# A change to a kernel

A Trainium2 kernel in raw Bass. Each change is traced through the code before it is run; then its result is given, and at the end why.

## The inputs

From the reference program:

~~~python
kernel_name = 'mk_lm_tower_d1_tok_ids1024_r4_fa41df'
~~~

The reference program's inputs, by name, type and shape:

~~~text
x: int32 [16, 256]
L0_tok_emb: float32 [8000, 256]
L0_tok_w_q: float32 [256, 256]
L0_tok_w_k: float32 [256, 256]
L0_tok_w_v: float32 [256, 256]
L0_tok_pos_enc: float32 [512, 256]
L0_attn_ln_w: float32 [256]
L0_attn_ln_b: float32 [256]
L0_attn_in_proj_w: float32 [1288, 256]
L0_attn_conv_w: float32 [768, 4]
L0_attn_conv_b: float32 [768]
L0_attn_dt_bias: float32 [8]
L0_attn_A_log: float32 [8]
L0_attn_D: float32 [8]
L0_attn_norm_w: float32 [512]
L0_attn_out_proj_w: float32 [256, 512]
L0_ffn_w_router: float32 [256, 8]
L0_ffn_w1: float32 [8, 256, 1024]
L0_ffn_w2: float32 [8, 1024, 256]
L0_ffn_bias: float32 [1, 1, 256]
~~~

## The kernel

This version passes the check below. Parts that the changes do not touch are left out, as marked.

~~~python
import concourse.bass as bass
from concourse import mybir
from contextlib import ExitStack
F32 = mybir.dt.float32
F32R = mybir.dt.float32r
BF16 = mybir.dt.bfloat16
I32 = mybir.dt.int32
U32 = mybir.dt.uint32
ALU = mybir.AluOpType
ACT = mybir.ActivationFunctionType
AX = mybir.AxisListType
P = 128
EPS = 1e-5
LOG_TERMS = [2 * c for c in (0.1401222997817208, 0.13999570405708373, 0.20010849539480854, 0.333332065661304)]
class Turn:
    def __init__(self, reg, shift=0):
        self.reg, self.shift = reg, shift
    def value(self, factor, rest):
        return self.reg * factor + (self.shift * factor + rest)
class Signal:
    def __init__(self, sem, steps=1, credit=0):
        self.sem, self.steps, self.credit = sem, steps, credit
    def __getitem__(self, p):
        return self.sem
    def now(self, r, p, step=None):
        step = self.steps if step is None else step
        return r.value(2 * self.steps, self.credit - 2 * self.steps + p * self.steps + step)
# ... lines 28 to 35 left out
    def now(self, r, p):
        return r.value(self.per_turn, self.credit)
# ... lines 38 to 40 left out
class Chain:
    def __init__(self, eng, sem, links, r=None, p=0, times=2):
        self.eng, self.sem, self.links, self.count = eng, sem, links, 0
        self.r, self.p, self.times = r, p, times
    def mark(self, ins):
        self.count += 1
        ins.then_inc(self.sem, 1)
        return self.count
    def wait(self, count=None):
        self.eng.wait_ge(self.sem, self.value(self.count if count is None else count))
# ... lines 51 to 54 left out
    def close(self):
        assert self.count == self.links, self.count
# ... lines 57 to 69 left out
def lm_block(nc, tokens, emb, w_qT, w_kT, w_v, pos_encT, ln_w, ln_b, in_wT, conv_w, conv_b, dt_bias, A_log,
# ... lines 71 to 73 left out
    VOCAB, DM = emb.shape
    KD = DM // P
    L = 2 * P
    NB = T // L
    PAIRS = NB // 2
    DI = out_wT.shape[0]
    NH = dt_bias.shape[1]
    HD = DI // NH
    KI = DI // P
    NS = P
    CC = DI + 2 * NS
    MC = CC // P
    TAPS = conv_w.shape[2]
    NE = w_router.shape[2]
    FF = w1.shape[1]
# ... lines 89 to 94 left out
    ROW = slots_dram.shape[1]
    C_W0, C_E0, C_TOK = DM, DM + 2, DM + 3
    assert (L, KD, MC, NS, TAPS) == (256, 2, 6, 128, 4) and NH * P == 1024 and NE == 8 and HD * NH == 4 * P
    FRONT_LINKS, BACK_LINKS, RESIDUAL_LINKS, ROUTING_LINKS, MOE_LINKS, N_EARLY, N_SMALL = 29, 4, 4, 14, 4, 2, 10
    with ExitStack() as ctx:
        def sb(name, shape, dt=F32, c=ctx):
            return c.enter_context(nc.sbuf_tensor(name, shape, dt))
        def sem(name):
            return ctx.enter_context(nc.semaphore(name))
# ... lines 104 to 107 left out
        ident = sb("ident", [P, P])
# ... lines 109 to 119 left out
        fb = lambda name, shape, dt=F32: sb(name, shape, dt, first)
# ... lines 121 to 144 left out
        dskip = fb("dskip", [P, NH])
# ... lines 146 to 155 left out
        def shared(later, *sooner):
            with ExitStack() as own:
                one = [sb(f"{later[0]}{p}", later[1], later[2], own) for p in range(2)]
            sets = [[fb(f"{name}{p}", shape) for name, shape in sooner] for p in range(2)]
# ... lines 160 to 166 left out
        xc = pair("xc", [P, MC, L])
        sz = pair("sz", [P, KD, DI])
        xs = pair("xs", [P, KD, DI])
        xdt = pair("xdt", [P, KD, DI])
        seg_hi, seg = shared(("seg_hi", [P, KD, NH, P], F32R), ("seg", [P, KD, NH, P]))
# ... lines 172 to 177 stand in the diff
        rows = pair("rows", [P, KD, ROW])
        v2T = pair("v2T", [P, KD, L])
        nmax = pair("nmax", [P, KD]); rsum = pair("rsum", [P, KD]); rinv = pair("rinv", [P, KD])
        stats = pair("stats", [P, KD, 6]); mv = pair("mv", [P, KD, 2])
        lnv = pair("lnv", [P, 2, KD]); lnr = pair("lnr", [P, 2, KD]); lnm = pair("lnm", [P, KD])
        hu_s = pair("hu_s", [P, KD]); shift = pair("shift", [P, 2, KD])
# ... lines 184 to 187 left out
        ea = pair("ea", [P, NH]); edec = pair("edec", [P, NH])
# ... lines 189 to 216 left out
        second.close()
        bank = [[ctx.enter_context(nc.psum_tensor(f"bank{p}{i}", [P, 512], F32)) for i in range(4)]
# ... lines 219 to 227 left out
        hold.counts = {nc.vector.engine: sem("dve_held"), nc.gpsimd.engine: sem("pool_held")}
        s_clamped = sem("s_clamped")
        s_below = sem("s_below")
        s_masks = sem("s_masks")
# ... lines 232 to 237 stand in the diff
        s_dump = sem("s_dump")
        idx_ready = signal("idx_ready", 1, 2)
        gathered = dma_signal("gathered", 16 * KD, 16 * KD)
        xT_psum = signal("xT_psum"); xT_ready = signal("xT_ready")
# ... lines 242 to 251 left out
        z_psum = signal("z_psum", 2); sz_ready = signal("sz_ready", 2)
        btg_psum = signal("btg_psum"); bs_ready = signal("bs_ready"); gm_ready = signal("gm_ready")
        xs_psum = signal("xs_psum", 2); xs_ready = signal("xs_ready", 2); xdt_ready = signal("xdt_ready", 2)
        seg_psum = signal("seg_psum", 4); decay_ready = signal("decay_ready", 4)
        edec_ready = signal("edec_ready"); xdec_ready = signal("xdec_ready")
        m_ready = [signal(f"m{c}_ready") for c in range(KD)]; skip_ready = signal("skip_ready", 2)
        yd_psum = signal("yd_psum", 2); yo_psum = signal("yo_psum")
        y_ready = signal("y_ready", 2); ss_ready = signal("ss_ready")
# ... lines 260 to 297 left out
        CHUNK = 2 * KD * FF // CHUNKS
# ... lines 299 to 302 left out
        def bc(ap, shape):
            return ap.to_broadcast(shape)
        GROUPS = (2, 0, 1)
        XBC_BANK, Z_BANK, SEG_BANK = (2, 0, 3), (2, 0), (1, 3, 0, 2)
# ... lines 307 to 313 stand in the diff
        x_bank = bank[1][0:2]
        y_bank = bank[1][2:4]
        block = ctx.enter_context(nc.Block(no_gpsimd_drain=True))
        @block.sync
        def _(sp):
# ... lines 319 to 327 left out
            small = [
                (lnw[:, :], ln_w), (lnb[:, :], ln_b), (alog[:, :], bc(A_log, [P, NH])), (nw[:, :], norm_w),
# ... lines 330 to 339 left out
            sp.dma_start(slots_dram.rearrange("(n p) c -> p n c", p=P),
                         zero_row[:, :].unsqueeze(1).to_broadcast([P, NSLOT // P, ROW])).then_inc(s_fill, 16)
            sp.dma_start(out[T:T + CAP, :].rearrange("(j p) n -> p j n", p=P),
                         zero_row[:, 0:DM].unsqueeze(1).to_broadcast([P, JS, DM])).then_inc(s_dump, 16)
# ... lines 344 to 390 left out
        def _(pool):
# ... lines 392 to 454 left out
            def norm_roots(r, p):
# ... lines 456 to 461 left out
                g.tensor_scalar(hu_s[p][:, :], lnr[p][:, 0, :], 1.0, 1.0, ALU.mult, ALU.add).then_inc(hu_coef[p], 1)
            def segment_inputs(r, p, c):
                pool.wait_ge(a_ready[p], a_ready.now(r, p))
                for part, a_part in ((seg_hi, a_hi), (seg_lo, a_lo)):
                    ins = g.tensor_tensor(part[p][:, c, :, :], bc(tri[:, :].unsqueeze(1), [P, NH, P]),
                                          bc(a_part[p][:, c, :].unsqueeze(2).bitcast(F32), [P, NH, P]), ALU.mult)
                ins.then_inc(seg_in[p], 1)
            def decayed_x(r, p):
                pool.wait_ge(edec_ready[p], edec_ready.now(r, p))
                pool.wait_ge(xdt_ready[p], xdt_ready.now(r, p, 1))
                g.tensor_tensor(xdec[p][:, :].rearrange("p (h d) -> p h d", h=NH),
                                xdt[p][:, 0, :].rearrange("p (h d) -> p h d", h=NH),
                                bc(edec[p][:, :].unsqueeze(2), [P, NH, HD]), ALU.mult).then_inc(xdec_ready[p], 1)
            def skip_x(r, p, c):
                pool.wait_ge(xs_ready[p], xs_ready.now(r, p, c + 1))
# ... lines 477 to 482 stand in the diff
            def second_root(r, p):
                pool.wait_ge(lv2_ready[p], lv2_ready.now(r, p))
                g.tensor_tensor(lr2[p][:, :], lv2[p][:, :], neg_half[:, 0:KD], ALU.pow).then_inc(lr2_ready[p], 1)
                pool.wait_ge(lr2_ready[p], lr2_ready.now(r, p))
                g.tensor_tensor(nm2[p][:, :], lm2[p][:, :], lr2[p][:, :], ALU.mult).then_inc(nm2_ready[p], 1)
            def with_bias(r, p):
                pool.wait_ge(hb_stored[p], hb_stored.before(r, p))
                pool.wait_ge(h2_ready[p], h2_ready.now(r, p))
                g.tensor_tensor(hb[p][:, :, :], h2[p][:, :, :], bc(bias_b[:, :].unsqueeze(1), [P, KD, DM]),
                                ALU.add).then_inc(hb_ready[p], 1)
            def describe_rows(t, p):
                hold(pool, tok_next[p], tok_next.now(t, p, 0))
                hold(pool, ohs_ready[p], ohs_ready.now(t, p))
                g.tensor_copy(rows[p][:, :, C_TOK].bitcast(I32), tok_iota[:, :])
                g.tensor_copy(rows[p][:, :, C_E0], topf[p][:, :, 0])
                g.tensor_tensor(rows[p][:, :, C_W0:C_W0 + 2], top[p][:, :, 0:2],
                                bc(linv[p][:, :].unsqueeze(2), [P, KD, 2]), ALU.mult).then_inc(row_info[p], 1)
                g.tensor_tensor(tok_iota[:, :], tok_iota[:, :], tok_step[:, :], ALU.add).then_inc(tok_next[p], 1)
            def scatter_rows(t, p):
# ... lines 502 to 504 left out
                for c in range(KD):
                    for k in range(2):
                        g.indirect_dma_start(
                            slots_dram, bass.IndirectOffsetOnAxis(ap=slot[p][:, 2 * c + k:2 * c + k + 1], axis=0),
                            rows[p][:, c, :], None, bounds_check=NSLOT - 1, oob_is_err=False)\
                            .then_inc(scattered[p], 16)
            def free_rows(t, p):
                pool.wait_ge(scattered[p], scattered.now(t, p))
                pool.sem_inc(rows_free[p], 1)
            def half(p, f, b, t, nf, final=False):
# ... lines 515 to 528 stand in the diff
                        describe_rows(t, p)
                    scatter_rows(t, p)
                    return
                if b:
                    decayed_x(b, q)
                norm_roots(f, p)
# ... lines 535 to 542 stand in the diff
                    scale_w_out()
                if t:
# ... lines 545 to 550 stand in the diff
                if b:
                    gated_root(b, q)
                segment_inputs(f, p, 0)
                if t:
                    free_rows(t, p)
                    with_bias(t, p)
                if b:
                    second_root(b, q)
# ... lines 559 to 566 left out
            def add_rows(n, q, j):
                hold(pool, ye_ready, n * JS + (2 + j + 1 - JS))
                g.indirect_dma_start(out, bass.IndirectOffsetOnAxis(ap=tok_slot[q][:, j:j + 1], axis=0),
                                     ye[q][:, j, :], None, compute_op=ALU.add).then_inc(added, 16)
# ... lines 571 to 601 left out
        def _(act):
            sc = nc.scalar
            act.wait_ge(s_wqk, 1)
            sc.activation(wqk[:, :, :].rearrange("p k n -> p (k n)"), bank[0][0][:, :], ACT.Copy,
                          scale=float(DM) ** -0.5).then_inc(s_wqk, 1)
            def copy(dst, src, signal_, func=ACT.Copy, **kw):
                sc.activation(dst, src, func, **kw).then_inc(signal_, 1)
# ... lines 609 to 619 left out
            def normed(r, p):
                act.wait_ge(hu_coef[p], hu_coef.now(r, p))
                for c in range(KD):
                    ins = sc.activation(hn[p][:, c, :], bank[p][0][:, c * DM:(c + 1) * DM], ACT.Identity,
                                        scale=lnr[p][:, 1, c:c + 1], bias=shift[p][:, 1, c:c + 1])
                ins.then_inc(hn_ready[p], 1)
            def norm_2(t, p):
                act.wait_ge(nm2_ready[p], nm2_ready.now(t, p))
                act.wait_ge(rows_free[p], rows_free.before(t, p))
                for c in range(KD):
                    ins = sc.activation(rows[p][:, c, 0:DM], h2[p][:, c, :], ACT.Identity,
                                        scale=lr2[p][:, c:c + 1], bias=nm2[p][:, c:c + 1])
                ins.then_inc(v2_ready[p], 1)
            def residuals(r, p):
                for c in range(KD):
                    ins = sc.activation(hu[p][:, c, :], bank[p][0][:, c * DM:(c + 1) * DM], ACT.Identity,
                                        scale=hu_s[p][:, c:c + 1], bias=shift[p][:, 0, c:c + 1])
                ins.then_inc(hu_ready[p], 1)
            def mixer_input(r, p):
                act.wait_ge(hnT_psum[p], hnT_psum.now(r, p))
                for dst in (hT_hi, hT):
                    for k in range(KD):
                        ins = sc.activation(dst[p][:, k, :], bank[p][1][:, k * L:(k + 1) * L], ACT.Identity,
                                            scale=lnw[:, k:k + 1], bias=lnb[:, k:k + 1])
# ... lines 644 to 649 left out
            def last_tap(r, p, i):
                j = GROUPS[i]
                act.wait_ge(xbc_psum[p], xbc_psum.now(r, p, i + 1))
                for h in range(2):
                    m = 2 * j + h
                    ins = sc.activation(xc[p][:, m, :], bank[p][XBC_BANK[i]][:, h * L:(h + 1) * L], ACT.Identity,
                                        scale=cw[:, m, TAPS - 1:TAPS], bias=cb[:, m:m + 1])
                ins.then_inc(tap_ready[p], 1)
            def silu_conv(r, p, i):
                j = GROUPS[i]
                act.wait_ge(conv_done[p], conv_done.now(r, p, i + 1))
                both = flat(xc[p][:, 2 * j:2 * j + 2, :])
                copy(both, both, xc_ready[p], ACT.Silu)
# ... lines 663 to 665 left out
            def state_copy(r, p):
                act.wait_ge(btg_psum[p], btg_psum.now(r, p))
                sc.activation(across[p][:, :], bank[1 - p][3][:, 0:P], ACT.Copy)
                copy(ea[p][:, :], bank[1 - p][3][:, 3 * P:3 * P + NH], bs_ready[p])
            def carry_exp(r, p):
                act.wait_ge(bs_ready[p], bs_ready.now(r, p))
                sc.activation(ea[p][:, :], ea[p][:, :], ACT.Exp)
            def state_inputs(r, p):
                act.wait_ge(btg_psum[p], btg_psum.now(r, p))
                sc.activation(across[p][:, :], bank[p][3][:, 0:P], ACT.Copy)
                copy(ea[p][:, :], bank[p][3][:, 3 * P:3 * P + NH], bs_ready[p], ACT.Exp)
            def decay(r, p, i):
                act.wait_ge(seg_psum[p], seg_psum.now(r, p, i + 1))
                c, half_ = i // 2, i % 2
                copy(seg[p][:, c, 4 * half_:4 * half_ + 4, :].rearrange("p h l -> p (h l)"),
                     bank[p][SEG_BANK[i]][:, :], decay_ready[p], ACT.Exp)
# ... lines 682 to 690 stand in the diff
            def square(r, p, c):
                act.wait_ge(y_ready[p], y_ready.now(r, p, c + 1))
                ins = sc.activation(sz[p][:, c, :], y[p][:, c, :], ACT.Square, accum_out=ss[p][:, c:c + 1])
                if c == KD - 1:
                    ins.then_inc(ss_ready[p], 1)
            def squares(r, p):
                act.wait_ge(y_ready[p], y_ready.now(r, p))
                for c in range(KD):
                    square(r, p, c)
            def transposed_y(r, p, c):
                act.wait_ge(yT_psum[p], yT_psum.now(r, p, c + 1))
                copy(flat(yT[p][:, c, :, :]), bank[p][YT_BANK[c]][:, :], yT_ready[p])
            def transposed_rows(t, p):
                act.wait_ge(v2T_psum[p], v2T_psum.now(t, p))
                copy(flat(v2T[p][:, :, :]), bank[p][2][:, :], v2T_ready[p])
            def router_exp(t, p):
                act.wait_ge(lg_ready[p], lg_ready.now(t, p))
                copy(flat(le[p][:, :, :]), flat(lg[p][:, :, :]), le_ready[p], ACT.Exp)
            def half(p, f, b, t, nf, final=False):
                q = 1 - p
                if b and not f:
                    silu_conv(b, q, 0)
# ... lines 713 to 734 stand in the diff
                    silu_conv(b, q, 0)
                if f:
                    query_side(f, p)
                if b:
                    silu_conv(b, q, 1)
                    silu_z(b, q, 0)
                    silu_z(b, q, 1)
                    silu_conv(b, q, 2)
                if f:
                    score_exps(f, p)
                if f and not b:
                    act.wait_ge(s_small, 16 * N_SMALL)
                    sc.activation(neg_a[:, :], alog[:, :], ACT.Exp).then_inc(s_nega, 1)
# ... lines 748 to 793 left out
            def experts(r, last):
                for g in range(2 * NG):
# ... lines 796 to 805 left out
                    if last and g == 2 * NG - 2:
                        for j in (2, 3):
                            act.wait_ge(ye_ready, 2 + JS * (NE - 1) + j)
                            act.wait_ge(y_psum, Y0 + JS * (NE - 1) + j + 1)
                            sc.activation(ye[1][:, j, :], y_bank[j % 2][:, 0:DM], ACT.Copy,
                                          scale=w_slot[1][:, j:j + 1]).then_inc(ye_ready, 1)
# ... lines 812 to 814 left out
            sc.activation(xe_hi[0][:, 1, :], x_bank[1][:, :], ACT.Copy).then_inc(first_high, 1)
            run_experts(sc.Fori, experts)
        @block.vector
        def _(dve):
# ... lines 819 to 826 left out
            prep.wait()
            prep.mark(vc.tensor_tensor(tok_neg[:, :], tok_neg[:, :], tok_all[:, 0:N_TILES], ALU.add))
            prep.wait()
# ... lines 830 to 835 left out
            def embedded(r, p):
                dve.wait_ge(xT_psum[p], xT_psum.now(r, p))
                vc.scalar_tensor_tensor(out=flat(xT[p][:, :, :]), in0=bank[p][3][:, :], scalar=float(DM) ** 0.5,
                                        in1=flat(posT[:, :, :]), op0=ALU.mult, op1=ALU.add).then_inc(xT_ready[p], 1)
            dve.wait_ge(s_early, 16 * N_EARLY)
            embedded(Turn(1), 0)
            def half(p, f, b, t, nf, final=False):
                front = Chain(dve, front_chain, FRONT_LINKS, f, p)
                back = Chain(dve, back_chain, BACK_LINKS, b, 1 - p)
                routing = Chain(dve, routing_chain, ROUTING_LINKS, t, p)
                def norm_stats(ch, p, src, st6, mean_var):
                    for c in range(KD):
                        last = ch.mark(vc.bn_stats(st6[:, c, :], src[:, c, :]))
                    hold(dve, ch.sem, ch.value(last))
                    for c in range(KD):
                        last = ch.mark(vc.bn_aggr(mean_var[:, c, :], st6[:, c, :]))
                    ch.wait()
# ... lines 853 to 856 left out
                def scale_v(r, p):
                    dve.wait_ge(probs_ready[p], probs_ready.now(r, p))
                    front.mark(vc.reciprocal(rinv[p][:, :], rsum[p][:, :]))
                    front.wait()
                    dve.wait_ge(v_psum[p], v_psum.now(r, p))
                    vc.tensor_tensor(v[p][:, :, :], bank[p][2][:, :].rearrange("p (c d) -> p c d", c=KD),
                                     bc(rinv[p][:, :].unsqueeze(2), [P, KD, DM]), ALU.mult).then_inc(v_ready[p], 1)
# ... lines 864 to 874 left out
                def dt_in(r, p):
                    dve.wait_ge(dt_psum[p], dt_psum.now(r, p))
                    vc.tensor_tensor(dty[p][:, :, :], bank[p][1][:, 0:KD * NH].rearrange("p (c h) -> p c h", c=KD),
                                     bc(dtb[:, :].unsqueeze(1), [P, KD, NH]), ALU.add).then_inc(dty_ready[p], 1)
                def softplus(r, p, n):
# ... lines 880 to 884 left out
                    elif n <= terms + 8:
                        front.wait(softplus.last)
# ... lines 887 to 913 left out
                def conv(r, p, i):
# ... lines 915 to 917 left out
                    for back in range(1, TAPS):
                        for h in range(2):
                            m = 2 * j + h
                            if done[h]:
                                front.wait(done[h])
# ... lines 923 to 941 left out
                def mask_scores(r, p, where):
                    dve.wait_ge(bs_ready[p], bs_ready.now(r, p))
                    vc.tensor_tensor(gm[p][:, :, :], bank[where][3][:, P:3 * P].rearrange("p (c l) -> p c l", c=KD),
                                     bc(tri[:, :].unsqueeze(1), [P, KD, P]), ALU.mult).then_inc(gm_ready[p], 1)
                def times_dt_early(r, p, c):
                    dve.wait_ge(xs_psum[p], xs_psum.now(r, p, c + 1))
                    vc.tensor_tensor(heads(xdt[p][:, c, :]), heads(bank[(p, 1 - p)[c]][2][:, :]),
                                     bc(dt_[p][:, c, :].unsqueeze(2), [P, NH, HD]), ALU.mult).then_inc(xdt_ready[p], 1)
                def times_dt(r, p, c):
                    dve.wait_ge(xs_ready[p], xs_ready.now(r, p, c + 1))
                    vc.tensor_tensor(heads(xdt[p][:, c, :]), heads(bank[p][XS_BANK[c]][:, :]),
                                     bc(dt_[p][:, c, :].unsqueeze(2), [P, NH, HD]), ALU.mult).then_inc(xdt_ready[p], 1)
                def decay_scores(r, p, c):
                    dve.wait_ge(decay_ready[p], decay_ready.now(r, p, 2 * c + 2))
                    dve.wait_ge(edec_ready[p], edec_ready.now(r, p))
                    dve.wait_ge(gm_ready[p], gm_ready.now(r, p))
                    vc.tensor_tensor(seg[p][:, c, :, :], seg[p][:, c, :, :], bc(gm[p][:, c, :].unsqueeze(1), [P, NH, P]),
                                     ALU.mult).then_inc(m_ready[c][p], 1)
                def gated(r, p, c, last):
                    dve.wait_ge(sz_ready[p], sz_ready.now(r, p, c + 1))
                    back.wait(last)
                    vc.tensor_tensor(y[p][:, c, :], y[p][:, c, :], sz[p][:, c, :], ALU.mult).then_inc(y_ready[p], 1)
                def first_y(r, p):
                    dve.wait_ge(yd_psum[p], yd_psum.now(r, p, 1))
                    dve.wait_ge(skip_ready[p], skip_ready.now(r, p, 1))
                    own = back.mark(vc.tensor_tensor(y[p][:, 0, :], bank[p][YD_BANK[0]][:, :], xs[p][:, 0, :], ALU.add))
                    gated(r, p, 0, own)
                def carried_y(r, p):
                    dve.wait_ge(yo_psum[p], yo_psum.now(r, p))
                    carried_y.last = back.mark(vc.tensor_tensor(heads(y[p][:, 1, :]), heads(bank[p][3][:, :]),
                                                                bc(ea[p][:, :].unsqueeze(2), [P, NH, HD]), ALU.mult))
                def second_y(r, p):
                    back.wait(carried_y.last)
                    dve.wait_ge(skip_ready[p], skip_ready.now(r, p, 2))
                    back.mark(vc.tensor_tensor(y[p][:, 1, :], y[p][:, 1, :], xs[p][:, 1, :], ALU.add))
                    back.wait()
# ... lines 978 to 983 stand in the diff
                        .then_inc(msq_ready[p], 1)
                def residual_sum(r, p, where):
                    dve.wait_ge(out_psum[p], out_psum.now(r, p))
                    dve.wait_ge(rms_ready[p], rms_ready.now(r, p))
                    dve.wait_ge(hu_ready[p], hu_ready.now(r, p))
                    for c in range(KD):
                        ins = vc.scalar_tensor_tensor(out=h2[p][:, c, :], in0=bank[where][0][:, c * DM:(c + 1) * DM],
                                                      scalar=rms[p][:, c:c + 1], in1=hu[p][:, c, :],
                                                      op0=ALU.mult, op1=ALU.add)
                    ins.then_inc(h2_ready[p], 1)
                def residual_norm(r, p):
                    own = Chain(dve, residual_chain, RESIDUAL_LINKS, r, p)
                    hold(dve, h2_ready[p], h2_ready.now(r, p))
                    norm_stats(own, p, h2[p], stats2[p], mv2[p])
                    vc.tensor_scalar(lm2[p][:, :], mv2[p][:, :, 0], -1.0, None, ALU.mult)
                    vc.tensor_scalar(lv2[p][:, :], mv2[p][:, :, 1], EPS, None, ALU.add).then_inc(lv2_ready[p], 1)
                    own.close()
                def residual(r, p, where):
                    residual_sum(r, p, where)
                    residual_norm(r, p)
                def router_in(t, p):
# ... lines 1005 to 1007 left out
                    routing.wait()
                    vc.tensor_tensor(lg[p][:, :, :], logits, bc(lmax[p][:, :].unsqueeze(2), [P, KD, NE]), ALU.add)\
                        .then_inc(lg_ready[p], 1)
                def router_top(t, p):
                    dve.wait_ge(le_ready[p], le_ready.now(t, p))
                    summed = routing.mark(vc.tensor_reduce(lsum[p][:, :], le[p][:, :, :], AX.X, ALU.add))
                    for c in range(KD):
                        last = routing.mark(vc.max(top[p][:, c, :], le[p][:, c, :]))
                    routing.wait(summed)
                    routing.mark(vc.reciprocal(linv[p][:, :], lsum[p][:, :]))
                    hold(dve, routing.sem, routing.value(last))
                    for c in range(KD):
                        routing.mark(vc.max_index(topi[p][:, c, :], top[p][:, c, :], le[p][:, c, :]))
                    routing.wait()
                    routing.mark(vc.tensor_copy(topf[p][:, :, :], topi[p][:, :, 0:2]))
                    routing.wait()
# ... lines 1024 to 1026 left out
                    routing.wait()
                    vc.tensor_tensor(ohs[p][:, :, :], oh[p][:, :, 0, :], oh[p][:, :, 1, :], ALU.add)\
                        .then_inc(ohs_ready[p], 1)
                def slots_of(t, p):
                    dve.wait_ge(pos_psum[p], pos_psum.now(t, p))
                    dve.wait_ge(slot_ready[p], slot_ready.before(t, p))
                    vc.tensor_tensor(ohp[p][:, :, :, :], oh[p][:, :, :, :],
                                     bc(bank[p][3][:, CHOICES:CHOICES + KD * NE].rearrange("p (c e) -> p c e", c=KD)
                                        .unsqueeze(2), [P, KD, 2, NE]), ALU.mult).then_inc(pos_taken[p], 1)
# ... lines 1036 to 1038 left out
                    routing.wait(summed)
# ... lines 1040 to 1042 left out
                    routing.wait(kept)
# ... lines 1044 to 1046 left out
                    routing.wait(placed)
                    vc.tensor_scalar(slot[p][:, :], sl[p][:, :], float(NSLOT), None, ALU.add).then_inc(slot_ready[p], 1)
                def describe_rows(t, p):
                    dve.wait_ge(tok_next[1 - p], tok_next.now(t, 1 - p))
                    dve.wait_ge(ohs_ready[p], ohs_ready.now(t, p))
                    vc.tensor_copy(rows[p][:, :, C_TOK].bitcast(I32), tok_iota[:, :])
                    vc.tensor_copy(rows[p][:, :, C_E0], topf[p][:, :, 0])
                    vc.tensor_tensor(rows[p][:, :, C_W0:C_W0 + 2], top[p][:, :, 0:2],
                                     bc(linv[p][:, :].unsqueeze(2), [P, KD, 2]), ALU.mult).then_inc(row_info[p], 1)
                def with_bias(r, p):
                    dve.wait_ge(hb_stored[p], hb_stored.before(r, p))
                    vc.tensor_tensor(hb[p][:, :, :], h2[p][:, :, :], bc(bias_b[:, :].unsqueeze(1), [P, KD, DM]),
                                     ALU.add).then_inc(hb_ready[p], 1)
                def count_choices(p):
                    for c in range(KD):
                        routing.mark(vc.tensor_tensor(oh_sum[:, :], oh_sum[:, :], ohs[p][:, c, :], ALU.add))
# ... lines 1063 to 1087 stand in the diff
                    query_max(f, p)
                if b:
                    mask_scores(b, q, q)
                if f:
                    scale_v(f, p)
                if b:
                    times_dt(b, q, 0)
                    decay_scores(b, q, 0)
                if f:
                    norm_1(f, p)
                if f and not b:
                    dve.wait_ge(s_small, 16 * N_SMALL)
                    dve.wait_ge(s_nega, 1)
                    prep.mark(vc.tensor_scalar(neg_a[:, :], neg_a[:, :], -1.0, None, ALU.mult))
                    prep.wait()
# ... lines 1103 to 1151 left out
            prep.wait()
            for m in range(CHUNKS // 2):
                dve.wait_ge(w_high, m + 1)
                at = slice(m * CHUNK, (m + 1) * CHUNK)
# ... lines 1156 to 1161 left out
            def experts(r, last):
                def slot_infos(e, q):
# ... lines 1164 to 1169 left out
                    ch.wait()
                    ch.mark(vc.tensor_tensor(wd[q][:, :], wd[q][:, :], is_first[q][:, :], ALU.mult))
                    ch.wait()
# ... lines 1173 to 1176 left out
                    ch.wait()
# ... lines 1178 to 1243 left out
        def _(pe):
            te = nc.tensor
            def keep_clock(spare, times):
                for _ in range(times):
                    te.matmul(bank[spare][1][:, 0:P], ident[:, :], ident[:, :], start=True, stop=True)
# ... lines 1249 to 1264 left out
            def half(p, f, b, t, nf, final=False):
# ... lines 1266 to 1334 left out
                def state_inputs(r, p, where):
# ... lines 1336 to 1339 left out
                    te.matmul(bank[where][3][:, 0:P], xc[p][:, KI, 0:P], xc[p][:, KI + 1, P:2 * P], start=True, stop=True)
                    for c in range(KD):
                        te.matmul(bank[where][3][:, (c + 1) * P:(c + 2) * P], xc[p][:, KI, c * P:(c + 1) * P],
                                  xc[p][:, KI + 1, c * P:(c + 1) * P], start=True, stop=True)
                    te.matmul(bank[where][3][:, 3 * P:3 * P + NH], tri[:, :], a_[p][:, 1, :], start=True, stop=True)\
                        .then_inc(btg_psum[p], 1)
                def segment_sums(r, p, i):
                    c, half = i // 2, i % 2
                    pe.wait_ge(seg_in[p], seg_in.now(r, p, c + 1))
                    if i == 1:
                        pe.wait_ge(conv_done[p], conv_done.now(r, p, 3))
                        pe.wait_ge(bs_ready[p], bs_ready.now(r, p))
                        pe.wait_ge(gm_ready[p], gm_ready.now(r, p))
# ... lines 1353 to 1359 stand in the diff
                                        part[p][:, c, 4 * half:4 * half + 4, :].rearrange("p h l -> p (h l)"),
                                        start=part is seg_hi, stop=part is seg_lo)
                    ins.then_inc(seg_psum[p], 1)
                def x_to_rows(r, p, c, where=None):
                    if c == 0:
                        pe.wait_ge(sz_ready[p], sz_ready.now(r, p, 1))
                        pe.wait_ge(xc_ready[p], xc_ready.now(r, p))
                    elif where is None:
                        pe.wait_ge(decay_ready[p], decay_ready.now(r, p, 1))
                    transposes(p if where is None else where, XS_BANK[c] if where is None else 2, [xc[p][:, m, c * P:(c + 1) * P] for m in range(KI)])\
                        .then_inc(xs_psum[p], 1)
                def across_chunks(r, p):
                    pe.wait_ge(decay_ready[p], decay_ready.now(r, p, 2))
                    pe.wait_ge(bs_ready[p], bs_ready.now(r, p))
                    pe.wait_ge(xdec_ready[p], xdec_ready.now(r, p))
                    te.matmul(bank[p][3][:, :], across[p][:, :], xdec[p][:, :], start=True, stop=True)\
                        .then_inc(yo_psum[p], 1)
# ... lines 1377 to 1400 stand in the diff
                    for c in range(KD):
                        project_rows(r, p, c, p)
                def to_v2T(t, p):
                    pe.wait_ge(v2_ready[p], v2_ready.now(t, p))
                    if f:
                        pe.wait_ge(v_ready[p], v_ready.now(f, p))
                    transposes(p, 2, [rows[p][:, c, k * P:(k + 1) * P] for k in range(KD) for c in range(KD)])\
                        .then_inc(v2T_psum[p], 1)
                def route(t, p):
                    pe.wait_ge(v2T_ready[p], v2T_ready.now(t, p))
                    for c in range(KD):
                        for k in range(KD):
                            ins = te.matmul(bank[p][3][:, c * NE:(c + 1) * NE], v2T[p][:, k, c * P:(c + 1) * P],
                                            wr[:, k, :], start=(k == 0), stop=(k == KD - 1))
                    ins.then_inc(logit_psum[p], 1)
                def choices_before(t, p):
                    pe.wait_ge(ohs_ready[p], ohs_ready.now(t, p))
                    for c in range(KD):
                        dst = bank[p][3][:, CHOICES + c * NE:CHOICES + (c + 1) * NE]
                        te.matmul(dst, before_b[:, :], ohs[p][:, c, :], start=True, stop=False)
                        for cc in range(c):
                            te.matmul(dst, ones_b[:, :], ohs[p][:, cc, :], start=False, stop=False)
                        ins = te.matmul(dst, ones_b[:, :], oh_sum[:, :], start=False, stop=True)
                    ins.then_inc(pos_psum[p], 1)
                q = 1 - p
                if b and not f:
# ... lines 1427 to 1451 stand in the diff
                    keep_clock(p, LAST["v2T"])
                    to_v2T(t, p)
                    choices_before(t, q)
                    keep_clock(p, LAST["route"])
                    route(t, p)
                    keep_clock(p, LAST["choices"])
                    choices_before(t, p)
                    return
                if not b:
                    keep_clock(q, FILL["t"])
# ... lines 1462 to 1482 left out
                if t:
                    to_v2T(t, p)
                if b:
                    x_to_rows(b, q, 1)
# ... lines 1487 to 1489 left out
                if b:
                    segment_sums(b, q, 3)
                    across_chunks(b, q)
                    own_chunk(b, q, 0)
                if not b:
                    keep_clock(q, FILL["hT"])
                if f:
                    to_hT(f, p)
                if b:
# ... lines 1499 to 1510 stand in the diff
                        pe.wait_ge(yT_ready[q], yT_ready.now(b, q, 1))
                    to_xT(nf, q)
                if f:
                    project_channels(f, p, 1)
                if b:
# ... lines 1516 to 1522 stand in the diff
            pe.wait_ge(s_wqk, 2)
            pe.wait_ge(s_early, 16 * N_EARLY)
            pe.wait_ge(s_below, 1)
            run_batches(te.Fori, half, PAIRS)
            keep_clock(0, 38)
            pe.wait_ge(part_done, 1)
            pe.sem_inc(y_psum, Y0)
            def three(out_, hi, lo, rhi, rlo, first_, last_):
                te.matmul(out_, hi, rhi, start=first_, stop=False)
                te.matmul(out_, hi, rlo, start=False, stop=False)
                return te.matmul(out_, lo, rhi, start=False, stop=last_)
            def experts(r, last):
                def turn_x(g):
                    q, half_ = g // NG % 2, g % NG
                    loaded = xe_loaded[half_]
                    pe.wait_ge(loaded[q], loaded.now(Turn(r, g // (2 * NG)), q))
# ... lines 1539 to 1544 left out
                def first_product(g):
# ... lines 1546 to 1548 left out
                    for m in range(KF):
                        i = KF * g + m
                        pe.wait_ge(hhi_ready, r * PER_TURN + (i + 1 - PER_TURN))
                        for k in range(KD):
                            at = slice(k * FF + m * P, k * FF + (m + 1) * P)
# ... lines 1554 to 1556 left out
                def second_product(g):
                    q = g // NG
                    pe.wait_ge(w2_split, r * 2 + (q - 1))
                    for j in range(4):
                        pe.wait_ge(ye_ready, r * (2 * JS) + (4 * g + j + 1 - 2 * JS))
                        for m in range(KF):
                            if j == 0:
                                pe.wait_ge(hlo_ready, r * PER_TURN + (2 + KF * g + m + 1 - PER_TURN))
                            at = slice(m * DM, (m + 1) * DM)
# ... lines 1566 to 1628 left out
~~~

## The check

Each version is built for the chip and then run in the instruction-level simulator with its race detector on. The run must end, and the outputs must be finite and agree with the reference within bounds. A version can fail by a data race, a semaphore race, a deadlock, NaN or inf, wrong values, a read of memory that it has not written, or a refusal by the build. The simulator fills memory that was never written with NaN and refuses most reads of bytes that still belong to an earlier tile.

## Change 1, to the kernel above

~~~diff
--- before.py
+++ after.py
@@ -172,6 +172,7 @@
         seg_lo, y, yT = shared(("seg_lo", [P, KD, NH, P], F32R), ("y", [P, KD, DI]), ("yT", [P, KD, KI, P]))
         gm = pair("gm", [P, KD, P])
         across = pair("across", [P, P])
+        skip_diag = fb("skip_diag", [P, KI, P])
         xdec = pair("xdec", [P, DI])
         h2 = pair("h2", [P, KD, DM])
         hb = pair("hb", [P, KD, DM])
@@ -232,6 +233,7 @@
         s_mask0 = sem("s_mask0")
         s_prep = sem("s_prep")
         s_nega = sem("s_nega")
+        s_diag = sem("s_diag")
         s_wqk = sem("s_wqk")
         s_template = sem("s_template")
         s_fill = sem("s_fill")
@@ -307,7 +309,7 @@
         CHOICES = KD * NE
         XS_BANK, YD_BANK, YT_BANK = (2, 1), (1, 0), (3, 1)
         FILL = dict(t=4, scores=4, attend=5, hT=18, dt=8)
-        DRAIN = dict(state=2, out=2)
+        DRAIN = dict(rows=2, seg2=3, state=1)
         LAST = dict(v2T=10, route=2, choices=9)
         PER_TURN = 2 * NG * KF
         h_bank = bank[0]
@@ -477,6 +479,11 @@
                 g.tensor_tensor(xs[p][:, c, :].rearrange("p (h d) -> p h d", h=NH),
                                 xs[p][:, c, :].rearrange("p (h d) -> p h d", h=NH),
                                 bc(dskip[:, :].unsqueeze(2), [P, NH, HD]), ALU.mult).then_inc(skip_ready[p], 1)
+            def skip_matrices():
+                g.tensor_tensor(skip_diag[:, :, :].rearrange("p m (j d) -> p m j d", j=2),
+                                bc(ident[:, :].rearrange("p (j d) -> p j d", j=2).unsqueeze(1), [P, KI, 2, HD]),
+                                bc(dskip[:, :].rearrange("p (m j) -> p m j", j=2).unsqueeze(3), [P, KI, 2, HD]),
+                                ALU.mult).then_inc(s_diag, 1)
             def gated_root(r, p):
                 pool.wait_ge(msq_ready[p], msq_ready.now(r, p))
                 g.tensor_tensor(rms[p][:, :], msq[p][:, :], neg_half[:, 0:KD], ALU.pow).then_inc(rms_ready[p], 1)
@@ -515,14 +522,9 @@
                 q = 1 - p
                 if not f:
                     if b:
-                        decayed_x(b, q)
-                        gated_root(t, p)
-                        pool.wait_ge(m_ready[KD - 1][q], m_ready[KD - 1].now(b, q))
-                        skip_x(b, q, 0)
-                        skip_x(b, q, 1)
-                        pool.wait_ge(y_ready[q], y_ready.now(b, q))
+                        second_root(t, p)
+                        pool.wait_ge(y_ready[q], y_ready.now(b, q, 1))
                         with_bias(Turn(b.reg, b.shift - 1), q)
-                        second_root(t, p)
                         gated_root(b, q)
                         with_bias(t, p)
                         second_root(b, q)
@@ -535,8 +537,11 @@
                 if not b:
                     low_half(1)
                 if b:
+                    pool.wait_ge(m_ready[KD - 1][q], m_ready[KD - 1].now(b, q))
                     skip_x(b, q, 0)
                     skip_x(b, q, 1)
+                if b and not t:
+                    skip_matrices()
                 if not final:
                     gather_next(f, p)
                 if not b:
@@ -545,6 +550,7 @@
                     describe_rows(t, p)
                     scatter_rows(t, p)
                 if not nf:
+                    gated_root(b, q)
                     segment_inputs(f, p, 0)
                     free_rows(t, p)
                     return
@@ -682,9 +688,13 @@
             def end_decay(r, p):
                 act.wait_ge(decay_ready[p], decay_ready.now(r, p, 2))
                 copy(edec[p][:, :], seg[p][:, 0, :, P - 1], edec_ready[p])
-            def late_rows(r, p, c):
-                act.wait_ge(xdt_ready[p], xdt_ready.now(r, p, c + 1))
-                copy(xs[p][:, c, :], bank[(p, 1 - p)[c]][2][:, :], xs_ready[p])
+            def decayed_x(r, p):
+                act.wait_ge(edec_ready[p], edec_ready.now(r, p))
+                act.wait_ge(xdt_ready[p], xdt_ready.now(r, p, 1))
+                for h in range(NH):
+                    at = slice(h * HD, (h + 1) * HD)
+                    ins = sc.activation(xdec[p][:, at], xdt[p][:, 0, at], ACT.Copy, scale=edec[p][:, h:h + 1])
+                ins.then_inc(xdec_ready[p], 1)
             def x_rows(r, p, c):
                 act.wait_ge(xs_psum[p], xs_psum.now(r, p, c + 1))
                 copy(xs[p][:, c, :], bank[p][XS_BANK[c]][:, :], xs_ready[p])
@@ -713,22 +723,21 @@
                     silu_conv(b, q, 1)
                     silu_z(b, q, 0)
                     silu_z(b, q, 1)
+                    silu_conv(b, q, 2)
                     state_copy(b, q)
-                    silu_conv(b, q, 2)
                     decay(b, q, 0)
                     decay(b, q, 1)
                     end_decay(b, q)
-                    late_rows(b, q, 0)
+                    decayed_x(b, q)
                     carry_exp(b, q)
                     decay(b, q, 2)
                     decay(b, q, 3)
-                    late_rows(b, q, 1)
+                    norm_2(t, p)
                     square(b, q, 0)
                     transposed_y(b, q, 0)
                     square(b, q, 1)
+                    transposed_rows(t, p)
                     transposed_y(b, q, 1)
-                    norm_2(t, p)
-                    transposed_rows(t, p)
                     router_exp(t, p)
                     return
                 if b:
@@ -978,6 +987,15 @@
                     dve.wait_ge(yd_psum[p], yd_psum.now(r, p))
                     own = back.mark(vc.tensor_tensor(y[p][:, 1, :], bank[p][YD_BANK[1]][:, :], y[p][:, 1, :], ALU.add))
                     gated(r, p, 1, own)
+                def last_y(r, p):
+                    dve.wait_ge(yd_psum[p], yd_psum.now(r, p, 1))
+                    dve.wait_ge(sz_ready[p], sz_ready.now(r, p))
+                    vc.tensor_tensor(y[p][:, 0, :], bank[p][YD_BANK[0]][:, :], sz[p][:, 0, :], ALU.mult)\
+                        .then_inc(y_ready[p], 1)
+                    back.wait(carried_y.last)
+                    dve.wait_ge(yd_psum[p], yd_psum.now(r, p))
+                    own = back.mark(vc.tensor_tensor(y[p][:, 1, :], bank[1 - p][3][:, :], y[p][:, 1, :], ALU.add))
+                    gated(r, p, 1, own)
                 def mean_square(r, p):
                     dve.wait_ge(ss_ready[p], ss_ready.now(r, p))
                     vc.tensor_scalar(msq[p][:, :], ss[p][:, :], 1.0 / DI, EPS, ALU.mult, ALU.add)\
@@ -1063,25 +1081,22 @@
                         routing.wait()
                 q = 1 - p
                 if b and not f:
+                    residual(t, p, p)
                     mask_scores(b, q, p)
                     segment_inputs(b, q, seg_hi, a_hi)
                     times_dt_early(b, q, 0)
                     segment_inputs(b, q, seg_lo, a_lo)
+                    decay_scores(b, q, 0)
                     times_dt_early(b, q, 1)
-                    decay_scores(b, q, 0)
                     decay_scores(b, q, 1)
-                    residual_sum(t, p, p)
                     carried_y(b, q)
-                    first_y(b, q)
-                    second_y(b, q)
-                    residual_norm(t, p)
+                    last_y(b, q)
                     mean_square(b, q)
                     residual(b, q, p)
                     router_in(t, p)
                     router_top(t, p)
                     slots_of(t, p)
                     count_choices(p)
-                    back.close()
                     routing.close()
                     return
                 if f:
@@ -1353,7 +1368,8 @@
                     if i == 2:
                         pe.wait_ge(sz_ready[p], sz_ready.now(r, p, 2))
                     if i == 3:
-                        pe.wait_ge(xs_ready[p], xs_ready.now(r, p, 1))
+                        if f:
+                            pe.wait_ge(xs_ready[p], xs_ready.now(r, p, 1))
                         pe.wait_ge(xdt_ready[p], xdt_ready.now(r, p, 1))
                     for part in (seg_hi, seg_lo):
                         ins = te.matmul(bank[p][SEG_BANK[i]][:, :], below_r[:, :],
@@ -1377,24 +1393,40 @@
                 def own_chunk(r, p, c):
                     pe.wait_ge(m_ready[c][p], m_ready[c].now(r, p))
                     if c == 0:
-                        if f:
-                            pe.wait_ge(xs_ready[p], xs_ready.now(r, p, 2))
+                        pe.wait_ge(xs_ready[p], xs_ready.now(r, p, 2))
                         pe.wait_ge(xdt_ready[p], xdt_ready.now(r, p, 2))
                     for h in range(NH):
                         ins = te.matmul(bank[p][YD_BANK[c]][:, h * HD:(h + 1) * HD], seg[p][:, c, h, :],
                                         xdt[p][:, c, h * HD:(h + 1) * HD], start=True, stop=True)
                     ins.then_inc(yd_psum[p], 1)
+                def skips(r, p, c):
+                    if c == 0:
+                        pe.wait_ge(decay_ready[p], decay_ready.now(r, p, 1))
+                    else:
+                        pe.wait_ge(s_diag, 1)
+                        pe.wait_ge(bs_ready[p], bs_ready.now(r, p))
+                        pe.wait_ge(gm_ready[p], gm_ready.now(r, p))
+                    for m in range(KI):
+                        te.matmul((bank[p][YD_BANK[0]], bank[1 - p][3])[c][:, m * P:(m + 1) * P], xc[p][:, m, c * P:(c + 1) * P],
+                                  skip_diag[:, m, :], start=(m == 0), stop=False)
+                def own_on_skips(r, p, c):
+                    pe.wait_ge(m_ready[c][p], m_ready[c].now(r, p))
+                    pe.wait_ge(xdt_ready[p], xdt_ready.now(r, p, c + 1))
+                    for h in range(NH):
+                        ins = te.matmul((bank[p][YD_BANK[0]], bank[1 - p][3])[c][:, h * HD:(h + 1) * HD], seg[p][:, c, h, :],
+                                        xdt[p][:, c, h * HD:(h + 1) * HD], start=False, stop=(h == NH - 1))
+                    ins.then_inc(yd_psum[p], 1)
                 def to_yT(r, p, c):
                     pe.wait_ge(y_ready[p], y_ready.now(r, p, c + 1))
                     transposes(p, YT_BANK[c], [y[p][:, c, k * P:(k + 1) * P] for k in range(KI)])\
                         .then_inc(yT_psum[p], 1)
-                def project_rows(r, p, c, where):
+                def project_rows(r, p, c, where, ks=range(KI)):
                     pe.wait_ge(w_out_ready, 1)
                     pe.wait_ge(yT_ready[p], yT_ready.now(r, p, c + 1))
-                    for k in range(KI):
+                    for k in ks:
                         ins = te.matmul(bank[where][0][:, c * DM:(c + 1) * DM], yT[p][:, c, k, :], w_out[:, k, :],
                                         start=(k == 0), stop=(k == KI - 1))
-                    if c == KD - 1:
+                    if c == KD - 1 and ks[-1] == KI - 1:
                         ins.then_inc(out_psum[p], 1)
                 def project_out(r, p):
                     pe.wait_ge(yT_ready[p], yT_ready.now(r, p))
@@ -1427,25 +1459,27 @@
                     project_z(b, q, 0)
                     project_z(b, q, 1)
                     state_inputs(b, q, p)
-                    project_rows(t, p, 0, p)
+                    keep_clock(p, DRAIN["rows"])
                     x_to_rows(b, q, 0)
                     segment_sums(b, q, 0)
+                    x_to_rows(b, q, 1, p)
                     segment_sums(b, q, 1)
-                    x_to_rows(b, q, 1, p)
-                    project_rows(t, p, 1, p)
+                    skips(b, q, 1)
+                    skips(b, q, 0)
+                    keep_clock(p, DRAIN["seg2"])
                     segment_sums(b, q, 2)
                     segment_sums(b, q, 3)
                     keep_clock(p, DRAIN["state"])
                     across_chunks(b, q)
-                    own_chunk(b, q, 0)
-                    own_chunk(b, q, 1)
+                    own_on_skips(b, q, 0)
+                    own_on_skips(b, q, 1)
                     to_yT(b, q, 0)
+                    to_v2T(t, p)
                     pe.wait_ge(h2_ready[p], h2_ready.now(t, p))
-                    project_rows(b, q, 0, p)
+                    project_rows(b, q, 0, p, range(KI // 2))
                     to_yT(b, q, 1)
-                    keep_clock(p, DRAIN["out"])
+                    project_rows(b, q, 0, p, range(KI // 2, KI))
                     project_rows(b, q, 1, p)
-                    to_v2T(t, p)
                     route(t, p)
                     return
                 if not f:
@@ -1499,12 +1533,13 @@
                     own_chunk(b, q, 1)
                 if t:
                     choices_before(t, p)
-                if b:
-                    to_yT(b, q, 0)
                 if not b:
                     keep_clock(q, FILL["dt"])
                 if f:
                     project_dt(f, p)
+                if b:
+                    to_yT(b, q, 0)
+                if f:
                     project_channels(f, p, 0)
                 if nf:
                     if b:
@@ -1516,7 +1551,7 @@
                     to_yT(b, q, 1)
                 if f:
                     project_channels(f, p, 2)
-                if b and nf:
+                if b:
                     project_out(b, q)
             to_xT(Turn(1), 0)
             keep_clock(1, 2)
~~~

### Trace

1. The hunks in order:
- `skip_diag` [128, 4, 128] F32, 2 KiB per partition, in `first`.
- Semaphore `s_diag`.
- `DRAIN` keys become rows, seg2, state.
- Pool `skip_matrices` writes `skip_diag`.
- Pool closing half (b, no f): `decayed_x`, `gated_root(t)` and both `skip_x` go; `second_root(t)` leads; the `y_ready` wait becomes step 1.
- Pool ordinary half: an `m_ready[1]` wait before `skip_x`; one `skip_matrices`; for `not nf`, `gated_root(b, q)`.
- ACT: `late_rows` becomes `decayed_x`; the closing half is reordered.
- DVE: `last_y`; closing order changed; `back.close()` dropped there.
- PE: the `xs_ready` wait in `segment_sums` applies only with f; `own_chunk` waits without condition; `skips`, `own_on_skips` and a split `project_rows` are added; the closing half is reordered.
- PE ordinary half: `to_yT(b, q, 0)` follows `project_dt`; `project_out(b, q)` runs without nf.

2. Values in `skip_diag`. HD = 64, NH = 8, KI = 4. Element [p, m, 64j+d] is `ident[p, 64j+d] * dskip[p, 2m+j]`. Channel 128m+64j+d belongs to head 2m+j, so the diagonal is right. `xc[:, m, time]` is stationary, so the output is [time, channel] = x·D. All operands are SBUF F32 with three free dimensions, a shape `ohp` also has. Pool touches no PSUM.

3. Who orders `skip_diag`? Its one write ends in `.then_inc(s_diag, 1)`, and PE does `pe.wait_ge(s_diag, 1)` in `skips(…,1)`, called before `skips(…,0)`. The condition `b and not t` describes the pipeline's fill. `dskip` is read after the pool's own `skip_x` calls, which read it too. The pool's wait for the small loads and the maker of `ident` are left out.

4. Accumulation bits. Take outer p=0, q=1. `skips(b,1,0)` writes bank[1][1] and `skips(b,1,1)` writes bank[0][3]. Product m=0 has start=True: it clears the bank's bits and writes columns 0:128. m=1..3 with start=False find clear bits and overwrite. The Trainium skill's PSUM page states this: `first_mm` clears the whole 2 KiB bank, and later products overwrite where clear and add where set. `own_on_skips` then adds all eight 64-column heads, with every bit set. Does anything in between start a group in those banks? `keep_clock(p, …)` writes bank[0][1]; segments 2 and 3 write bank[1][0] and bank[1][2]; `across_chunks` writes bank[1][3]. None hits bank[1][1] or bank[0][3]. The sums hold.

5. Are old contents consumed? bank[1][1] held segment 0; `skips` c=0 waits `decay_ready` 1. bank[0][3] held state products read by `state_copy` (ACT) and `mask_scores` (DVE); c=1 waits both `bs_ready` and `gm_ready`. Closed.

6. `x_to_rows(b,q,1,p)` now comes earlier and writes bank[0][2]. Its last contents were tile t's segment 3, consumed by `decay` before `m_ready[1]`, which `own_chunk(…,1)` awaited in the previous half. The reader, `times_dt_early(…,1)`, increments `xdt_ready` to 2; `own_on_skips(…,1)` waits for it before `to_v2T(t,p)` reuses the bank. Segment 3 over bank[1][2] needs only `xdt_ready` 1, since the ACT reader `late_rows` is gone.

7. `keep_clock` on bank[0][1]: this held yT chunk 1 of tile t. The previous half now runs `project_out(b,q)`, which waits for all of `yT_ready`. Its output bank[0][0] had held the YD chunk 1 product, read before `y_ready` 2, on which the second transpose depends. The closing `residual(t,p,p)` reads it after `out_psum`, and `project_rows(b,q,0,p,…)` waits `h2_ready` before overwriting.

8. Split projection: k=0,1, then k=2,3, then c=1. The transpose between goes to bank[1][1], so no start disturbs bank[0][0]. Chunk 0 is complete before chunk 1's start. `out_psum` increments only where `c == KD - 1 and ks[-1] == KI - 1`, once.

9. `last_y`: y0 = bank·sz. y1 = carried + bank[0][3], then gated. `back` has marks 1 and 2, and both waits use these counts. Four links are no longer reached in this closing half; any later wait on `back_chain` is left out. Does `y_ready` 1 cover `carried_y`'s read of bank[1][3] before `to_yT(…,0)` writes it? The Trainium skill calls VectorE a strict FIFO (tensor engine page), with DRAIN between ops; it warns that a dependent read still needs a semaphore. Here PE waits on a completion increment of a later DVE instruction that has `yd_psum` in front, the form in which `lv2_ready` also covers `lm2`. No DVE instruction reads unsynchronised data: y[1] is read after `back.wait(carried_y.last)`.

10. Shared memory: `y` and `yT` overlay `seg_lo`. y[1] is written after `yo_psum`, issued after segment 3 on PE, so all `seg_lo` reads are done. y[0] follows `yd_psum`.

11. `decayed_x` on ACT: eight Copy activations of 64 columns with a [P,1] scale; `ye` uses the same form. It waits for its own `edec_ready` and for `xdt_ready` 1. The last increments `xdec_ready` once. `carry_exp` precedes `decay` 3, whose count gates `decay_scores(…,1)`, which precedes `carried_y`, so `ea` is safe.

12. Closing-half cycle search.
- DVE starts `residual(t)`: `out_psum` and `rms_ready` come from the previous half (`project_out`, the new `gated_root`).
- `decay_scores(…,0)` needs segments 0 and 1 and `gm`, which do not need later DVE work. Segment 2 uses `segment_inputs`, issued earlier on DVE.
- PE `to_v2T(t)` needs `norm_2(t)`, which needs the pool's leading `second_root(t)` and DVE's residual.
- ACT then does square 0, yT 0, square 1, `transposed_rows`, yT 1; PE's order v2T, half projection, yT 1, rest feeds them in turn. No cycle.

13. Pool closing half: the old q tile's `with_bias` reads `h2[q]` before `residual(b,q)` rewrites it, because `gated_root(b,q)` follows on the pool and `residual_sum` waits `rms_ready`. The weaker `y_ready` wait opens nothing. `hb` still waits for `hb_stored`.

14. Ordinary halves. The pool waits `m_ready[1]` before `skip_x`. A cycle would need DVE to run `first_y` before `decay_scores(…,1)`, or to need later pool work. `norm_roots(f,p)` stays ahead of the wait; the rest of DVE's order is left out. PE puts `to_yT(b,q,0)` behind `project_dt(f,p)`; a cycle would need ACT to run `transposed_y(b,q,0)` before `mixer_input(f,p)`. That order is left out too. Neither is shown to be a fault.

15. Signal counts: `xs_ready` and `skip_ready` receive nothing from the closing b, and neither `last_y`, `own_on_skips` nor the f-guarded segment wait reads them there. The space total cannot be formed; growth is 2 KiB.

16. Weighing. No printed line gives a fault. The riskiest new access is the accumulation onto bank[0][3], closed by the `bs_ready`/`gm_ready` waits and the single `start=(m == 0)`. The residual risk is a deadlock from the unseen ACT or DVE order in step 14, then space. The forecast is that the version passes.

Verdict before the run: it passes the check (chance of passing: 81 in 100).

### Result

The version passed the check. It also gave the right result on a Trainium2 chip.

## Why change 1 passed

A near version failed with a data race:

~~~text
RaceCondition: Serialization hazard (Pool instruction with Q7 core 4 reading SBUF partitions 64-79 then Pool instruction with Q7 core 0 reading SBUF partitions 64-79): the earlier instruction is Pool instruction #52 and engine Pool is only synchronized with Pool instructions through #48 when the current instruction issues; two Q7 cores both reading, or both writing, the same 16 SBUF partitions at the same time can corrupt data and hang the Pool engine (seen on trn2 hardware). Make the Pool engine wait for the earlier instruction's completion before it issues the current one.
Earlier instruction:
[cut]
~~~

From that version to this one (the hunks that bear on the fault; 3 others are left out):

~~~diff
--- before.py
+++ after.py
@@ -481,9 +481,8 @@
                                 bc(dskip[:, :].unsqueeze(2), [P, NH, HD]), ALU.mult).then_inc(skip_ready[p], 1)
             def skip_matrices():
-                for j in range(2):
-                    at = slice(j * HD, (j + 1) * HD)
-                    ins = g.tensor_tensor(skip_diag[at, :, :], bc(ident[at, :].unsqueeze(1), [HD, KI, P]),
-                                          bc(dskip[at, j:NH:2].unsqueeze(2), [HD, KI, P]), ALU.mult)
-                    ins.then_inc(s_diag, 1)
+                g.tensor_tensor(skip_diag[:, :, :].rearrange("p m (j d) -> p m j d", j=2),
+                                bc(ident[:, :].rearrange("p (j d) -> p j d", j=2).unsqueeze(1), [P, KI, 2, HD]),
+                                bc(dskip[:, :].rearrange("p (m j) -> p m j", j=2).unsqueeze(3), [P, KI, 2, HD]),
+                                ALU.mult).then_inc(s_diag, 1)
             def gated_root(r, p):
                 pool.wait_ge(msq_ready[p], msq_ready.now(r, p))
~~~

The easiest place to break was the new Pool product that fills `skip_diag`. In the near version it ran as two instructions over `at = slice(j * HD, (j + 1) * HD)`. With HD = 64, the j = 1 instruction starts at partition 64. In a Pool compute instruction the Q7 cores are counted from the operand's start partition, so core 0 reads partitions 64-79 there, while in an instruction over all 128 partitions core 4 reads them.

The message names exactly that pair, and says Pool was synchronized only through #48 when the earlier instruction was #52. The j = 0 half covers only 0-63, where no core 4 reads 64-79. The earlier instruction is therefore likely the second `skip_x`, which stands just in front; the message does not name the lines.

The passing version issues one product over `skip_diag[:, :, :]`, with `ident` and `dskip` also read from partition 0. The two halves of the diagonal are now separated by `"p (j d) -> p j d"` along the free dimension. Each core then reads the same 16 partitions as in the neighbouring full-width `skip_x`, so no wait is needed between them.

The deciding rule, that two cores must not both read or both write the same 16 partitions at once, comes from the message. The GPSIMD page adds that consecutive Pool instructions are no barrier between cores.

The trace in hindsight. The outcome was reached without the point the near run exposes. Step 2 checked the index algebra and the operand shapes of `skip_diag`, and step 3 the semaphore to PE; neither compared the start partition of the new Pool instruction with its Pool neighbours. Steps 4 and 5 carried the forecast: one start per bank, and the waits before reuse. Steps 3, 9 and 14 left doubts on unprinted lines: the maker of `ident` and the small-load wait, later `back_chain` waits, and the ACT and DVE order in ordinary halves. The pass shows no fault reported there, and also settles the space doubt of step 15.

To carry over. When a Pool compute instruction is added, compare the start partition of its operands with those of the Pool instructions around it: a slice starting at 64 beside full-width work puts a different Q7 core on the same 16 partitions and, where both read or both write them, needs a completion wait or an explicit drain between the two, while a full-width form starting at 0 does not have this conflict with full-width work that also starts at 0.
